# Layer-phase work split between Vector and Pool, later-gather schedule, and the queue that issues the first x0 replica loads

A Trainium2 kernel in raw Bass, reviewed for correctness before it was run.

## The reference

~~~python
import numpy as np
import jax
import jax.numpy as jnp
def _softmax(x, axis=-1):
    return jax.nn.softmax(x, axis=axis)
def _gelu(x):
    return jax.nn.gelu(x, approximate=True)
def _silu(x):
    return jax.nn.silu(x)
def _sigmoid(x):
    return jax.nn.sigmoid(x)
def _layernorm(x, axis=-1, eps=1e-05):
    m = jnp.mean(x, axis=axis, keepdims=True)
    v = jnp.var(x, axis=axis, keepdims=True)
    return (x - m) / jnp.sqrt(v + eps)
def _scatter_add(tgt, idx, src, axis=0):
    return tgt.at[idx].add(src)
def _segment_sum(src, seg, n):
    return jax.ops.segment_sum(src, seg, n)
kernel_name = 'mk_dlrm_tower_d1_rec_r8_d7619b'
def setup_inputs(seed: int=0):
    np.random.seed(seed)
    _w = jnp.asarray
    def _rec_inputs():
        import jax
        import jax.numpy as jnp
        _tk = jax.random.key(seed)
        dense_ctx = jax.random.normal(jax.random.fold_in(_tk, 190), (1024, 16), jnp.float32)
        ids = jnp.stack([jax.random.randint(jax.random.fold_in(_tk, 200 + f), (1024,), 0, v, jnp.int32) for f, v in enumerate([1000, 1250, 1000, 125000, 1250, 125000, 1000, 1250, 1250, 125000, 12500, 12500, 125000, 1250, 125000, 125000, 12500, 1250, 1000, 12500, 12500, 1250, 1000, 1250, 1000, 1250, 1000, 1250, 12500, 1250, 1000, 1250])], axis=1)
        tbl_0 = 0.05 * jax.random.normal(jax.random.fold_in(_tk, 500 + 0), (1000, 16), jnp.float32)
        tbl_1 = 0.05 * jax.random.normal(jax.random.fold_in(_tk, 500 + 1), (1250, 16), jnp.float32)
        tbl_2 = 0.05 * jax.random.normal(jax.random.fold_in(_tk, 500 + 2), (1000, 16), jnp.float32)
        tbl_3 = 0.05 * jax.random.normal(jax.random.fold_in(_tk, 500 + 3), (125000, 16), jnp.float32)
        tbl_4 = 0.05 * jax.random.normal(jax.random.fold_in(_tk, 500 + 4), (1250, 16), jnp.float32)
        tbl_5 = 0.05 * jax.random.normal(jax.random.fold_in(_tk, 500 + 5), (125000, 16), jnp.float32)
        tbl_6 = 0.05 * jax.random.normal(jax.random.fold_in(_tk, 500 + 6), (1000, 16), jnp.float32)
        tbl_7 = 0.05 * jax.random.normal(jax.random.fold_in(_tk, 500 + 7), (1250, 16), jnp.float32)
        tbl_8 = 0.05 * jax.random.normal(jax.random.fold_in(_tk, 500 + 8), (1250, 16), jnp.float32)
        tbl_9 = 0.05 * jax.random.normal(jax.random.fold_in(_tk, 500 + 9), (125000, 16), jnp.float32)
        tbl_10 = 0.05 * jax.random.normal(jax.random.fold_in(_tk, 500 + 10), (12500, 16), jnp.float32)
        tbl_11 = 0.05 * jax.random.normal(jax.random.fold_in(_tk, 500 + 11), (12500, 16), jnp.float32)
        tbl_12 = 0.05 * jax.random.normal(jax.random.fold_in(_tk, 500 + 12), (125000, 16), jnp.float32)
        tbl_13 = 0.05 * jax.random.normal(jax.random.fold_in(_tk, 500 + 13), (1250, 16), jnp.float32)
        tbl_14 = 0.05 * jax.random.normal(jax.random.fold_in(_tk, 500 + 14), (125000, 16), jnp.float32)
        tbl_15 = 0.05 * jax.random.normal(jax.random.fold_in(_tk, 500 + 15), (125000, 16), jnp.float32)
        tbl_16 = 0.05 * jax.random.normal(jax.random.fold_in(_tk, 500 + 16), (12500, 16), jnp.float32)
        tbl_17 = 0.05 * jax.random.normal(jax.random.fold_in(_tk, 500 + 17), (1250, 16), jnp.float32)
        tbl_18 = 0.05 * jax.random.normal(jax.random.fold_in(_tk, 500 + 18), (1000, 16), jnp.float32)
        tbl_19 = 0.05 * jax.random.normal(jax.random.fold_in(_tk, 500 + 19), (12500, 16), jnp.float32)
        tbl_20 = 0.05 * jax.random.normal(jax.random.fold_in(_tk, 500 + 20), (12500, 16), jnp.float32)
        tbl_21 = 0.05 * jax.random.normal(jax.random.fold_in(_tk, 500 + 21), (1250, 16), jnp.float32)
        tbl_22 = 0.05 * jax.random.normal(jax.random.fold_in(_tk, 500 + 22), (1000, 16), jnp.float32)
        tbl_23 = 0.05 * jax.random.normal(jax.random.fold_in(_tk, 500 + 23), (1250, 16), jnp.float32)
        tbl_24 = 0.05 * jax.random.normal(jax.random.fold_in(_tk, 500 + 24), (1000, 16), jnp.float32)
        tbl_25 = 0.05 * jax.random.normal(jax.random.fold_in(_tk, 500 + 25), (1250, 16), jnp.float32)
        tbl_26 = 0.05 * jax.random.normal(jax.random.fold_in(_tk, 500 + 26), (1000, 16), jnp.float32)
        tbl_27 = 0.05 * jax.random.normal(jax.random.fold_in(_tk, 500 + 27), (1250, 16), jnp.float32)
        tbl_28 = 0.05 * jax.random.normal(jax.random.fold_in(_tk, 500 + 28), (12500, 16), jnp.float32)
        tbl_29 = 0.05 * jax.random.normal(jax.random.fold_in(_tk, 500 + 29), (1250, 16), jnp.float32)
        tbl_30 = 0.05 * jax.random.normal(jax.random.fold_in(_tk, 500 + 30), (1000, 16), jnp.float32)
        tbl_31 = 0.05 * jax.random.normal(jax.random.fold_in(_tk, 500 + 31), (1250, 16), jnp.float32)
        _rk = jax.random.fold_in(_tk, 7)
        W_top1 = 0.0693375 * jax.random.normal(jax.random.fold_in(_tk, 801), (208, 512), jnp.float32)
        W_top2 = 0.0441942 * jax.random.normal(jax.random.fold_in(_tk, 802), (512, 256), jnp.float32)
        W_top3 = 0.0625 * jax.random.normal(jax.random.fold_in(_tk, 803), (256, 1), jnp.float32)
        b_top1 = jnp.zeros((512,), jnp.float32)
        b_top2 = jnp.zeros((256,), jnp.float32)
        return (dense_ctx, ids, tbl_0, tbl_1, tbl_2, tbl_3, tbl_4, tbl_5, tbl_6, tbl_7, tbl_8, tbl_9, tbl_10, tbl_11, tbl_12, tbl_13, tbl_14, tbl_15, tbl_16, tbl_17, tbl_18, tbl_19, tbl_20, tbl_21, tbl_22, tbl_23, tbl_24, tbl_25, tbl_26, tbl_27, tbl_28, tbl_29, tbl_30, tbl_31, W_top1, b_top1, W_top2, b_top2, W_top3)
    dense_ctx, ids, tbl_0, tbl_1, tbl_2, tbl_3, tbl_4, tbl_5, tbl_6, tbl_7, tbl_8, tbl_9, tbl_10, tbl_11, tbl_12, tbl_13, tbl_14, tbl_15, tbl_16, tbl_17, tbl_18, tbl_19, tbl_20, tbl_21, tbl_22, tbl_23, tbl_24, tbl_25, tbl_26, tbl_27, tbl_28, tbl_29, tbl_30, tbl_31, W_top1, b_top1, W_top2, b_top2, W_top3 = _rec_inputs()
    def _L0_rec_setup():
        import jax, jax.numpy as jnp
        import numpy as np
        B, M, D = (2048, 32, 16)
        LAYERS = [64, 64, 64]
        key = jax.random.key(seed)
        ks = jax.random.split(key, 4)
        inp = {'embeddings': jax.random.normal(ks[0], (B, M, D), dtype=jnp.float32)}
        hk_1 = M
        for i, hk in enumerate(LAYERS):
            scale = (2.0 / (M * hk_1 + hk)) ** 0.5
            inp[f'W{i}'] = jax.random.normal(ks[i + 1], (M, hk_1, hk), dtype=jnp.float32) * scale
            hk_1 = hk
        return inp
    _L0_rec_all = _L0_rec_setup()
    _L0_rec_in = {k: v for k, v in _L0_rec_all.items() if k in ('W0', 'W1', 'W2')}
    del _L0_rec_all
    return {'dense_ctx': dense_ctx, 'ids': ids, 'tbl_0': tbl_0, 'tbl_1': tbl_1, 'tbl_2': tbl_2, 'tbl_3': tbl_3, 'tbl_4': tbl_4, 'tbl_5': tbl_5, 'tbl_6': tbl_6, 'tbl_7': tbl_7, 'tbl_8': tbl_8, 'tbl_9': tbl_9, 'tbl_10': tbl_10, 'tbl_11': tbl_11, 'tbl_12': tbl_12, 'tbl_13': tbl_13, 'tbl_14': tbl_14, 'tbl_15': tbl_15, 'tbl_16': tbl_16, 'tbl_17': tbl_17, 'tbl_18': tbl_18, 'tbl_19': tbl_19, 'tbl_20': tbl_20, 'tbl_21': tbl_21, 'tbl_22': tbl_22, 'tbl_23': tbl_23, 'tbl_24': tbl_24, 'tbl_25': tbl_25, 'tbl_26': tbl_26, 'tbl_27': tbl_27, 'tbl_28': tbl_28, 'tbl_29': tbl_29, 'tbl_30': tbl_30, 'tbl_31': tbl_31, 'W_top1': W_top1, 'b_top1': b_top1, 'W_top2': W_top2, 'b_top2': b_top2, 'W_top3': W_top3, 'L0_rec_W0': _L0_rec_in['W0'], 'L0_rec_W1': _L0_rec_in['W1'], 'L0_rec_W2': _L0_rec_in['W2']}
def reference(dense_ctx, ids, tbl_0, tbl_1, tbl_2, tbl_3, tbl_4, tbl_5, tbl_6, tbl_7, tbl_8, tbl_9, tbl_10, tbl_11, tbl_12, tbl_13, tbl_14, tbl_15, tbl_16, tbl_17, tbl_18, tbl_19, tbl_20, tbl_21, tbl_22, tbl_23, tbl_24, tbl_25, tbl_26, tbl_27, tbl_28, tbl_29, tbl_30, tbl_31, W_top1, b_top1, W_top2, b_top2, W_top3, L0_rec_W0, L0_rec_W1, L0_rec_W2):
    import jax
    import jax.numpy as jnp
    def _L0_rec_ref(embeddings, W0, W1, W2):
        import jax, jax.numpy as jnp
        import numpy as np
        B, M, D = (2048, 32, 16)
        LAYERS = [64, 64, 64]
        x0 = embeddings
        xk = x0
        outs = []
        for W in (W0, W1, W2):
            xk = jax.nn.relu(jnp.einsum('bmd,bhd,mhk->bkd', x0, xk, W))
            outs.append(jnp.sum(xk, axis=2))
        return jnp.concatenate(outs, axis=1)
    e = jnp.stack([tbl_0[ids[:, 0]], tbl_1[ids[:, 1]], tbl_2[ids[:, 2]], tbl_3[ids[:, 3]], tbl_4[ids[:, 4]], tbl_5[ids[:, 5]], tbl_6[ids[:, 6]], tbl_7[ids[:, 7]], tbl_8[ids[:, 8]], tbl_9[ids[:, 9]], tbl_10[ids[:, 10]], tbl_11[ids[:, 11]], tbl_12[ids[:, 12]], tbl_13[ids[:, 13]], tbl_14[ids[:, 14]], tbl_15[ids[:, 15]], tbl_16[ids[:, 16]], tbl_17[ids[:, 17]], tbl_18[ids[:, 18]], tbl_19[ids[:, 19]], tbl_20[ids[:, 20]], tbl_21[ids[:, 21]], tbl_22[ids[:, 22]], tbl_23[ids[:, 23]], tbl_24[ids[:, 24]], tbl_25[ids[:, 25]], tbl_26[ids[:, 26]], tbl_27[ids[:, 27]], tbl_28[ids[:, 28]], tbl_29[ids[:, 29]], tbl_30[ids[:, 30]], tbl_31[ids[:, 31]]], axis=1)
    z = _L0_rec_ref(e, L0_rec_W0, L0_rec_W1, L0_rec_W2)
    z = z.reshape(z.shape[0], -1)
    h = jnp.concatenate([z, dense_ctx], axis=1)
    h = jnp.maximum(h @ W_top1 + b_top1, 0.0)
    h = jnp.maximum(h @ W_top2 + b_top2, 0.0)
    y = h @ W_top3
    return y
_drawn_inputs = setup_inputs
def setup_inputs(seed=0):
    import zlib
    import numpy as np
    out = dict(_drawn_inputs(seed))
    spreads = {'b_top1': (0.0, 2.0), 'b_top2': (0.0, 0.8)}
    factors = {'tbl_0': 8.0,
     'tbl_1': 8.0,
     'tbl_2': 8.0,
     'tbl_3': 8.0,
     'tbl_4': 8.0,
     'tbl_5': 8.0,
     'tbl_6': 8.0,
     'tbl_7': 8.0,
     'tbl_8': 8.0,
     'tbl_9': 8.0,
     'tbl_10': 8.0,
     'tbl_11': 8.0,
     'tbl_12': 8.0,
     'tbl_13': 8.0,
     'tbl_14': 8.0,
     'tbl_15': 8.0,
     'tbl_16': 8.0,
     'tbl_17': 8.0,
     'tbl_18': 8.0,
     'tbl_19': 8.0,
     'tbl_20': 8.0,
     'tbl_21': 8.0,
     'tbl_22': 8.0,
     'tbl_23': 8.0,
     'tbl_24': 8.0,
     'tbl_25': 8.0,
     'tbl_26': 8.0,
     'tbl_27': 8.0,
     'tbl_28': 8.0,
     'tbl_29': 8.0,
     'tbl_30': 8.0,
     'tbl_31': 8.0,
     'L0_rec_W0': 3.544,
     'L0_rec_W1': 8.0,
     'L0_rec_W2': 8.0,
     'dense_ctx': 7.172}
    for name, (base, spread) in spreads.items():
        noise = np.random.default_rng([zlib.crc32(name.encode()), seed]).standard_normal(out[name].shape)
        drawn = base * np.exp(spread * noise) if base else spread * noise
        out[name] = jnp.asarray(drawn.astype(out[name].dtype))
    for name, factor in factors.items():
        out[name] = (out[name] * factor).astype(out[name].dtype)
    return out
~~~

## The kernel before

This version failed with a semaphore race:

~~~text
SemaphoreRace: Activation (I-3993) increments semaphore 116:saved_first from 32 to 48 and is not ordered after SP (I-80)'s wait for it >= 32, which can be met by SP (I-74) (incremented it to 16), SP (I-75) (incremented it to 32) and also by SP (I-75) (incremented it to 32) and this update: on hardware the wait may pass after either.
~~~

Parts that the change does not touch are left out, as marked.

~~~python
from contextlib import ExitStack
import numpy as np
import concourse.bass as bass
from concourse import mybir
F32 = mybir.dt.float32
I32 = mybir.dt.int32
BF16 = mybir.dt.bfloat16
ALU = mybir.AluOpType
ACT = mybir.ActivationFunctionType
AX_X = mybir.AxisListType.X
B, M, D = 1024, 32, 16
H = 64
P = 128
NT = B // P
SIDES, BLOCKS, ROWS = 2, 2, 32
COLS = ROWS * D
WIDE = BLOCKS * COLS
TILES = M * H // P
TILES0 = 16 * M // P
F1, F2 = 512, 256
NCTX = 16
PARTS = 3
K3 = H + NCTX
A, Bs = 0, 1
QUADS, Q = 4, 32
SLOTS = M // QUADS
TURNS = 2
V, W, X = range(3)
ROTATIONS = np.array([[1, 2, 3, 4], [6, 9, 11, 14], [12, 13, 15, 16]])
GROUPS = 16
PER_GROUP = P // GROUPS
X_ROWS = M + M // 2
PITCH = B * D + 1088
E_SHIFT = (2, 3)
LAYER0 = ((0, 0, 0), (1, 0, 1), (2, 1, 2), (3, 1, 1))
LAYER0_FIRST = ((0, 0, 0), (2, 1, 2), (1, 0, 1), (3, 1, 1))
X0_GROUPS = 3
WRAP = SLOTS
PHASES = [(0, 0, A), (0, 1, A), (0, 0, Bs), (0, 2, A), (0, 1, Bs)]
for _i in range(NT):
    PHASES += [(_i, 2, A)] if _i > 0 else []
    PHASES += [(_i + 1, 0, A)] if _i + 1 < NT else []
    PHASES += [(_i, 2, Bs)]
    if _i + 1 < NT:
        PHASES += [(_i + 1, 0, Bs), (_i + 1, 1, A), (_i + 1, 1, Bs)]
NUMBER = {ph: n for n, ph in enumerate(PHASES)}
def pool_share(i, layer, side):
    if layer == 0:
        return 0
    if i == 0:
        return 4
    if i == NT - 1 or (i == NT - 2 and layer == 2):
        return 5
    return {(1, A): 4, (1, Bs): 4, (2, A): 3, (2, Bs): 2}[layer, side]
POOL_AT = {0: (), 2: (5, 10), 3: (4, 8, 11), 4: (3, 6, 9, 11), 5: (2, 4, 6, 8, 10)}
LATE_AT = (5, 7, 9, 11)
def tile_of(turn, slot):
    return turn * SLOTS + slot % 2 * (SLOTS // 2) + slot // 2
def steps_of(i, layer, side):
    if layer == 0:
        return [("dve", tile, bank, sb) for tile, bank, sb in (LAYER0_FIRST if (i, side) == (0, A) else LAYER0)]
    share = pool_share(i, layer, side)
    dve = [("dve", tile_of(turn, s), turn, s) for turn in range(TURNS)
           for s in range(SLOTS - share if turn == 0 else SLOTS)]
    pool = [("pool", tile_of(0, s), 0, s) for s in range(SLOTS - share, SLOTS)]
    out = []
    for k, step in enumerate(dve):
        at = POOL_AT[share] if (i, layer) != (0, 1) or side else LATE_AT
        while pool and at[share - len(pool)] == k:
            out.append(pool.pop(0))
        out.append(step)
    return out
STEPS = [steps_of(*ph) for ph in PHASES]
STEP_ENDS = np.cumsum([len(s) for s in STEPS]).tolist()
DVE_STEPS = [(n, k) for n, s in enumerate(STEPS) for k, step in enumerate(s) if step[0] == "dve"]
POOL_STEPS = [(n, k) for n, s in enumerate(STEPS) for k, step in enumerate(s) if step[0] == "pool"]
DVE_COUNT = {nk: c + 1 for c, nk in enumerate(DVE_STEPS)}
POOL_COUNT = {nk: c + 1 for c, nk in enumerate(POOL_STEPS)}
def step_count(n, k):
    return STEP_ENDS[n] - len(STEPS[n]) + k + 1
def last_use(n, bank):
    return max(DVE_COUNT[n, k] for k, step in enumerate(STEPS[n]) if step[0] == "dve" and step[2] == bank)
def slot_users(i, side, slot, who, count):
    return max([count[n, k] for layer in (1, 2) for n in [NUMBER[i, layer, side]]
                for k, step in enumerate(STEPS[n]) if step[0] == who and step[3] == slot], default=0)
RING, POOL_RING, ACCS, OUTS = 6, 4, 3, 2
IN_PHASE = {(0, 1, A): 0, (0, 2, A): 6, (0, 1, Bs): 6, (0, 2, Bs): 6, (1, 1, A): 7, (1, 1, Bs): 7}
EARLY = 20
def later_gathers():
    queue = [(j, m) for j in range(2, NT) for m in range(M)]
    out = {}
    at = 0
    for i, layer, side in PHASES:
        count = {0: 0, 1: (M - EARLY) // 2, 2: EARLY // 2}[layer]
        count = IN_PHASE.get((i, layer, side), 0 if i == 0 else count)
        out[i, layer, side] = queue[at:at + count]
        at += count
    return out
LATER = later_gathers()
SUM_ROWS = [(layer, side) for layer in range(3) for side in range(SIDES)]
LAST_IN3 = Bs * BLOCKS * ROWS
SUMS = {}
for _n, _ph in enumerate(PHASES[:-1]):
    SUMS.setdefault(next(m for m in range(_n + 1, len(PHASES)) if PHASES[m][1]), []).append(_ph)
def sums_after(n, k):
    at = {1: (8,), 2: (7, 9)}[len(SUMS[n])] if n in SUMS else ()
    return [SUMS[n][at.index(k)]] if k in at else []
SUMMED = [ph for n in sorted(SUMS) for ph in SUMS[n]] + [PHASES[-1]]
H1_AT, H2_AT, Y_AT = (1, Bs, 12), (2, A, 6), (2, A, 13)
PICKED = (((0, 2), (6, 24)), ((18, 22, 26, 30),), ((4, 8), (1,)), ((7, 17, 27),), ((13, 21, 29),), ((23, 25), (31,)))
PICKS = [(0, g) for g in range(6)] + [(1, g) for g in range(4)]
LINES, PER_LINE = 125, (8, 10)
MOST = max(PER_LINE)
WHOLE = 1.5 * 2 ** 23
SPREAD_AT = (0, 1, 2, 3, 0, 1, 4, 4, 4, 4)
ACC_AT = (0, 1, 2, 0, 1, 2, 1, 2, 1, 2)
HOTS = 3
PICKED_EVEN = 3
def earlier_user(banks, q):
    return max([k + 1 for k in range(q) if banks[k] == banks[q]], default=0)
ALL_PICKED = sorted(m for group in PICKED for run in group for m in run)
GATHERED = [[m for m in range(M) if m not in [t for j, g in PICKS if j == i for run in PICKED[g] for t in run]]
            for i in range(NT)]
FIRST_GATHERS = [[m for m in GATHERED[0] if m % 2 == odd] for odd in range(2)]
FIRST_SAVES = 4
W0_LOADS = 12
LOADED_BY_ACT = (0, 2, 18, 22, 4, 8, 7, 13, 23, 25)
N_TOP_LOADS = 6
TURNED = ((0, 0, A),)
def build(nc, ids, ctx_t, tables, sel, ident, w0a, w0b, w0d, w1, w2, wt1, bt1, wt2, bt2, wt3, out):
    with ExitStack() as stack:
        def sb(name, shape, dt=F32):
            return stack.enter_context(nc.sbuf_tensor(name, shape, dt))
        def sem(name):
            return stack.enter_context(nc.semaphore(name))
        w0_sb = sb("w0_sb", [P, TILES0, H])
        w0d_sb = sb("w0d_sb", [P, H])
        w1_sb = sb("w1_sb", [P, TILES, H])
        w2_sb = sb("w2_sb", [P, TILES, H])
        wt1_sb = sb("wt1_sb", [P, 2, F1])
        wt2_sb = sb("wt2_sb", [P, F1 // P, F2])
        wt3_sb = sb("wt3_sb", [P, F2 // P])
        bt1_sb = sb("bt1_sb", [P, F1 // P])
        bt2_sb = sb("bt2_sb", [P, F2 // P])
        idx = sb("idx", [P, NT, M], I32)
        emb = sb("emb", [P, 2, M, D])
        x0rep = sb("x0rep", [P, X0_GROUPS, SLOTS, WIDE])
        lay = sb("lay", [P, SIDES, len(E_SHIFT), WIDE])
        squares = sb("squares", [P, SIDES, WIDE])
        xk_copy = sb("xk_copy", [P, SIDES, WIDE])
        z = sb("z", [P, RING, WIDE])
        z_pool = sb("z_pool", [P, POOL_RING, WIDE])
        quotient = sb("quotient", [P, len(PER_LINE), M])
        line = sb("line", [P, 2, len(PER_LINE), M], BF16)
# ... lines 155 to 169 left out
        y_last = sb("y_last", [1, P])
        flat = x0rep[:, X0_GROUPS - 1].rearrange("p s c -> p (s c)")
        lines_end = len(ALL_PICKED) * MOST * D
        lines = flat[0:LINES, 0:lines_end].rearrange("p (t c) -> p t c", c=MOST * D)
# ... lines 174 to 176 left out
        def per_line(m):
            return tables[m].shape[0] // LINES
        def of_group(g):
            group = [m for run in PICKED[g] for m in run]
            n = per_line(group[0])
            return group, len(group), n, PER_LINE.index(n)
        w0a_sb, w0b_sb = [z[:, n, 0:TILES0 * H].rearrange("p (t k) -> p t k", t=TILES0) for n in range(2)]
        xk = stack.enter_context(nc.psum_tensor("xk", [P, TURNS, WIDE], F32))
        acc = stack.enter_context(nc.psum_tensor("acc", [P, ACCS, COLS], F32))
        top = stack.enter_context(nc.psum_tensor("top", [P, COLS], F32))
        def spread_bank(q):
            k = SPREAD_AT[q]
            return xk[:, k // 2, k % 2 * COLS:(k % 2 + 1) * COLS] if k < 4 else top
        w0ab_in = sem("w0ab_in")
        w0_summed = sem("w0_summed")
# ... lines 192 to 202 left out
        gathered = [sem(f"gathered{e}") for e in range(2)]
        saved_first = sem("saved_first")
        x0_saved = [sem(f"x0_saved{e}") for e in range(2)]
        counted = sem("counted")
# ... lines 207 to 213 left out
        masked = sem("masked")
        picked = sem("picked")
        cleared_out = sem("cleared_out")
        picked_out = sem("picked_out")
        w0d_in = sem("w0d_in")
        ctx_in = sem("ctx_in")
        lay_in = [[sem(f"lay_in{side}_{n}") for n in range(len(E_SHIFT))] for side in range(SIDES)]
        rows_turned = sem("rows_turned")
        rows_copied = sem("rows_copied")
        rows_in = [sem(f"rows_in{side}") for side in range(SIDES)]
        x0_in = [[sem(f"x0_in{g}_{s}") for s in range(SLOTS)] for g in range(X0_GROUPS)]
        squares_ready = sem("squares_ready")
        xk_copied = sem("xk_copied")
        xk_ready = [sem(f"xk_ready{turn}") for turn in range(TURNS)]
        half_filled = sem("half_filled")
        z_ready = sem("z_ready")
        z_pool_ready = sem("z_pool_ready")
        step_done = sem("step_done")
        acc_taken = sem("acc_taken")
        reduced = sem("reduced")
        cleared = sem("cleared")
        inputs_in = sem("inputs_in")
        unit_ready = sem("unit_ready")
        unit_taken = sem("unit_taken")
        y_out = sem("y_out")
        last_out = sem("last_out")
        last_summed = sem("last_summed")
        last_in12 = sem("last_in12")
        last_in3_act = sem("last_in3_act")
        last_in3_dve = sem("last_in3_dve")
        last_h1_made = sem("last_h1_made")
        last_h1_act = sem("last_h1_act")
        last_h1_dve = sem("last_h1_dve")
        last_h2_made = sem("last_h2_made")
        last_h2_act = sem("last_h2_act")
        last_h2_dve = sem("last_h2_dve")
        last_y_made = sem("last_y_made")
        last_y_taken = sem("last_y_taken")
        x0_rows = nc.dram_tensor("x0_rows", (X_ROWS, PITCH), F32)
        w0_twice = nc.dram_tensor("w0_twice", (P // M, 2, M * TILES0 * H), F32).ap()
        w1_wrap = nc.dram_tensor("w1_wrap", (P, WRAP, H), F32)
        w2_wrap = nc.dram_tensor("w2_wrap", (P, WRAP, H), F32)
        block = stack.enter_context(nc.Block())
        def lays_before(i, side):
            return sum((j, 0, side) not in TURNED for j in range(i + 1))
        def copied_before(n):
            return sum(PHASES[m][1] < 2 for m in range(n + 1))
        def load_w0(queue, lo, hi):
            here_by = [0 * ROTATIONS[V], 0 * ROTATIONS[W], ROTATIONS[V], 0 * ROTATIONS[X]]
            there_by = [ROTATIONS[V], ROTATIONS[W], ROTATIONS[W], ROTATIONS[X]]
            for t, q in [divmod(n, P // M) for n in range(lo, hi)]:
                shift = int(there_by[t][q] - here_by[t][q])
                r = (shift - 1) // 2
                first = 0 if shift % 2 == 0 else 1
                start = int(first - here_by[t][q]) % M
                rows = w0_twice[q].rearrange("n (r t k) -> (n r) t k", r=M, t=TILES0)[start:start + M, t, :]
                tiles = w0_sb[r::PER_GROUP, 0:TILES0:TILES0 - 1, :] if shift % 2 == 0 else w0_sb[r::PER_GROUP, 1:3, :]
                queue.dma_start(tiles, rows.rearrange("(g e) k -> g e k", e=2)).then_inc(w0_in, 16)
        def make_wrap(queue, wrap, src, done):
            for at, t in ((0, TILES - WRAP // 2), (WRAP // 2, 0)):
                queue.dma_start(bass.AP(wrap, at * H, [[WRAP * H, P], [1, WRAP // 2 * H]]),
                                src[:, t:t + WRAP // 2, :].rearrange("p t k -> p (t k)")).then_inc(done, 16)
        def columns(i, side):
            return (i * SIDES + side) * WIDE
        def load_x0(queue, i, side, slot):
            g = (i * SIDES + side) % X0_GROUPS
            src = bass.AP(x0_rows, slot * PITCH + columns(i, side),
                          [[2 * PITCH, GROUPS], [0, PER_GROUP], [1, WIDE]])
            queue.dma_start(x0rep[:, g, slot, :], src).then_inc(x0_in[g][slot], 16)
        def save_first(queue, odd):
            queue.wait_ge(gathered_first[odd], 16 * len(FIRST_GATHERS[odd]))
            queue.wait_ge(picked_out, PICKED_EVEN if odd == 0 else len(PICKED))
            for lo, hi, row in ((0, M, odd), (0, X_ROWS - M, M + odd)):
                dst = bass.AP(x0_rows, row * PITCH, [[D, P], [2 * PITCH, (hi - lo) // 2], [1, D]])
                queue.dma_start(dst, emb[:, 0, lo + odd:hi:2, :]).then_inc(saved_first, 16)
        def load_lines(queue, by_act, g):
            for m in of_group(g)[0]:
                if (m in LOADED_BY_ACT) == by_act:
                    queue.dma_start(lines[:, ALL_PICKED.index(m), 0:per_line(m) * D],
                                    tables[m].rearrange("(p j) d -> p (j d)", p=LINES)).then_inc(lines_in[g], 16)
        @block.sync
        def _(sp):
            sp.dma_start(idx[:, 0, :], ids[0:P, :]).then_inc(idx_first_in, 16)
            load_lines(sp, False, 0)
            for dst, src in ((w0a_sb, w0a), (w0b_sb, w0b)):
                sp.dma_start(dst, src).then_inc(w0ab_in, 16)
            sp.dma_start(idx[:, 1, :], ids[P:2 * P, :]).then_inc(idx_second_in, 16)
            load_lines(sp, False, 1)
            sp.wait_ge(w0_summed, 2)
            for n in range(2):
                sp.dma_start(w0_twice[:, n, :].rearrange("q (r t k) -> q r t k", r=M, t=TILES0), w0a_sb).then_inc(w0_twice_in, 16)
            for g in range(2, len(PICKED)):
                load_lines(sp, False, g)
            make_wrap(sp, w1_wrap, w1, w1_wrap_in)
            sp.dma_start(idx[:, 2:NT, :], ids[2 * P:B, :].rearrange("(t p) m -> p t m", p=P)).then_inc(idx_in, 16)
            def save_x0(i, lo, hi, row, done):
                dst = bass.AP(x0_rows, row * PITCH + i * P * D, [[D, P], [PITCH, hi - lo], [1, D]])
                sp.dma_start(dst, emb[:, i % 2, lo:hi, :]).then_inc(done, 16)
            def load_lay(i, side, n):
                src = bass.AP(x0_rows, E_SHIFT[n] * PITCH + columns(i, side),
                              [[2 * PITCH, GROUPS], [2 * PITCH, PER_GROUP], [1, WIDE]])
                sp.dma_start(lay[:, side, n, :], src).then_inc(lay_in[side][n], 16)
            def load_rows(i, side):
                if i == 0:
                    sp.wait_ge(cleared, 1)
                sp.dma_start(squares[0:M, side, :],
                             bass.AP(x0_rows, columns(i, side), [[PITCH, M], [1, WIDE]])).then_inc(rows_in[side], 16)
            def load_side(i, side):
                if i > 0:
                    sp.wait_ge(step_done, STEP_ENDS[NUMBER[i - 1, 0, side]])
                load_rows(i, side)
                load_lay(i, side, 0)
                if i > 0:
                    load_lay(i, side, 1)
                for slot in range(SLOTS):
                    bi, bs = divmod(i * SIDES + side - X0_GROUPS, SIDES)
                    if bi >= 0:
                        sp.wait_ge(z_ready, slot_users(bi, bs, slot, "dve", DVE_COUNT))
                        used = slot_users(bi, bs, slot, "pool", POOL_COUNT)
                        if used:
                            sp.wait_ge(z_pool_ready, used)
                    load_x0(sp, i, side, slot)
                    if slot == 1 and i == 0:
                        load_lay(i, side, 1)
            save_first(sp, 0)
            sp.wait_ge(w0_twice_in, 32)
            load_w0(sp, W0_LOADS, W0_LOADS + 2)
            sp.wait_ge(saved_first, 32)
            for slot in (0, 2, 4):
                load_x0(sp, 0, A, slot)
            load_w0(sp, W0_LOADS + 2, TILES0 * P // M)
            sp.wait_ge(saved_first, 64)
            load_rows(0, A)
            for slot in (5, 6, 7):
                load_x0(sp, 0, A, slot)
            load_side(0, Bs)
            sp.dma_start(wt1_sb[:, 0, :], wt1[0:P, :]).then_inc(top_in, 16)
            sp.dma_start(wt1_sb[0:K3, 1, :], wt1[P:P + K3, :]).then_inc(top_in, 16)
            sp.dma_start(wt2_sb[:], wt2.rearrange("(t p) n -> p t n", p=P)).then_inc(top_in, 16)
            sp.dma_start(wt3_sb[:], wt3).then_inc(top_in, 16)
            sp.dma_start(bt1_sb[:], bt1).then_inc(top_in, 16)
            sp.dma_start(bt2_sb[:], bt2).then_inc(top_in, 16)
            for i in range(1, NT):
                turn = (i + 1) // 2
                sp.wait_ge(gathered[i % 2], 16 * sum(len(GATHERED[j]) for j in range(i, 0, -2)))
                if i == 1:
                    sp.wait_ge(picked_out, len(PICKS))
                save_x0(i, 0, M, 0, x0_saved[i % 2])
                save_x0(i, 0, X_ROWS - M, M, x0_saved[i % 2])
                sp.wait_ge(x0_saved[i % 2], 32 * turn)
                load_side(i, A)
                load_side(i, Bs)
                if i > 1:
                    sp.wait_ge(unit_taken, 3 * (i - 2) + 3)
                    sp.dma_start(in3[H:K3, :], ctx_t[:, (i - 1) * P:i * P]).then_inc(ctx_in, 16)
                    sp.dma_start(out[i - 2:i - 1, :].rearrange("o p -> p o"), y_sb[:]).then_inc(y_out, 16)
            i = NT
            sp.wait_ge(unit_taken, 3 * (i - 2) + 3)
            sp.dma_start(in3[H:K3, :], ctx_t[:, (i - 1) * P:i * P]).then_inc(ctx_in, 16)
            sp.dma_start(out[i - 2:i - 1, :].rearrange("o p -> p o"), y_sb[:]).then_inc(y_out, 16)
            sp.wait_ge(last_y_taken, 1)
            sp.dma_start(out[NT - 1:NT, :], y_last[:]).then_inc(y_out, 16)
            sp.wait_ge(y_out, 16 * NT)
        @block.gpsimd
        def _(pool):
            def gather(i, m, landed):
                pool.indirect_dma_start(
                    out=emb[:, i % 2, m, :], out_offset=None, in_=tables[m],
                    in_offset=bass.IndirectOffsetOnAxis(ap=idx[:, i, m:m + 1], axis=0),
                ).then_inc(landed, 16)
            pool.iota(ident_f[:], [[1, P]], base=0, channel_multiplier=-1, allow_small_or_imprecise_dtypes=True
                      ).then_inc(counted, 1)
            pool.iota(count_p[:], [[0, 1]], base=0, channel_multiplier=1, allow_small_or_imprecise_dtypes=True
                      ).then_inc(counted, 1)
            pool.iota(count_j[:], [[1, MOST]], base=0, channel_multiplier=0, allow_small_or_imprecise_dtypes=True
                      ).then_inc(counted, 1)
            pool.iota(from_row[:].rearrange("p (g e) -> p g e", e=PER_GROUP), [[1, GROUPS], [1, PER_GROUP]],
                      base=E_SHIFT[0] // 2, channel_multiplier=-1, allow_small_or_imprecise_dtypes=True).then_inc(counted, 1)
            pool.wait_ge(idx_first_in, 16)
            for g, group in enumerate(FIRST_GATHERS):
                for m in group:
                    gather(0, m, gathered_first[g])
            pool.wait_ge(idx_second_in, 16)
            for m in GATHERED[1]:
                gather(1, m, gathered[1])
            def gather_later(j, m):
                if m == 0:
                    if j == 2:
                        pool.wait_ge(idx_in, 16)
                        pool.wait_ge(saved_first, 16 * FIRST_SAVES)
                    else:
                        pool.wait_ge(x0_saved[j % 2], 32 * ((j - 1) // 2))
                gather(j, m, gathered[j % 2])
            for n, (i, layer, side) in enumerate(PHASES):
                if layer == 0:
                    continue
                later = LATER[i, layer, side]
                mine = [k for k, step in enumerate(STEPS[n]) if step[0] == "pool"]
                done = 0
                for c, k in enumerate(mine):
# ... lines 414 to 416 left out
                    done = more
                    slot = STEPS[n][k][3]
                    g = i * SIDES + side
                    pool.wait_ge(x0_in[g % X0_GROUPS][slot], 16 * (g // X0_GROUPS + 1))
                    pool.wait_ge(xk_copied, copied_before(NUMBER[i, layer - 1, side]))
                    count = POOL_COUNT[n, k]
                    if count > POOL_RING:
                        pool.wait_ge(step_done, step_count(*POOL_STEPS[count - 1 - POOL_RING]))
                    pool.tensor_mul(z_pool[:, (count - 1) % POOL_RING, :], x0rep[:, g % X0_GROUPS, slot, :],
                                    xk_copy[:, side, :]).then_inc(z_pool_ready, 1)
        @block.tensor
        def _(pe):
# ... lines 429 to 433 left out
            def columns_of(m, half):
                return slice(m * P + half * H, m * P + (half + 1) * H)
            def make_h1(i):
                if i == 0:
# ... lines 438 to 463 left out
            def make_last():
# ... lines 465 to 481 left out
                for k in range(F1 // P):
                    if k % 2 == 0:
                        pe.wait_ge(last_h1_act, k // 2 + 1)
                    else:
                        pe.wait_ge(last_h1_dve, k // 2 + 1)
                    for m in range(F2 // P):
# ... lines 488 to 517 left out
            def turn_rows(odd):
                pe.wait_ge(gathered_first[odd], 16 * len(FIRST_GATHERS[odd]))
                pe.wait_ge(picked_out, PICKED_EVEN if odd == 0 else len(PICKED))
                if odd:
                    pe.wait_ge(rows_copied, 1)
                else:
                    pe.wait_ge(hot, 4)
                for d in range(D):
# ... lines 526 to 562 left out
            for n, (i, layer, side) in enumerate(PHASES):
                w = {0: w0_sb, 1: w1_sb, 2: w2_sb}[layer]
                bank = acc[:, n % ACCS, :]
                if (i, layer, side) == (0, 2, A):
                    pe.wait_ge(w2_in, 16 * 12)
                if n >= ACCS:
                    pe.wait_ge(acc_taken, n - ACCS + 1)
                else:
                    pe.wait_ge(cleared_out, max(q + 1 for q in range(len(PICKS)) if ACC_AT[q] == n))
                if n == 1:
                    pe.wait_ge(w1_in, 16 * 12)
                for k, (who, tile, _, _) in enumerate(STEPS[n]):
                    if i > 0 and (layer, side, k) == H1_AT:
                        make_h1(i - 1)
                    if i > 0 and (layer, side, k) == H2_AT:
                        make_h2(i - 1)
                    if i > 0 and (layer, side, k) == Y_AT:
                        make_y(i - 1)
                    if who == "pool":
                        src = z_pool[:, (POOL_COUNT[n, k] - 1) % POOL_RING, :]
                        pe.wait_ge(z_pool_ready, POOL_COUNT[n, k])
                    else:
                        src = z[:, (DVE_COUNT[n, k] - 1) % RING, :]
                        pe.wait_ge(z_ready, DVE_COUNT[n, k])
                    last = k == len(STEPS[n]) - 1
                    if layer == 0 and last:
                        pe.wait_ge(squares_ready, i * SIDES + side + 1)
                        for c in range(BLOCKS):
                            pe.matmul(bank[c * H:(c + 1) * H, :], w0d_sb[:],
                                      squares[:, side, c * COLS:(c + 1) * COLS],
                                      start=False, stop=False)
                    for c in range(BLOCKS):
                        mm = pe.matmul(bank[c * H:(c + 1) * H, :], w[:, tile, :], src[:, c * COLS:(c + 1) * COLS],
                                       start=(k == 0), stop=last)
                    mm.then_inc(step_done, 1)
            make_last()
        @block.scalar
        def _(act):
            def load_w(dst, src, tiles, done, pieces):
                half = SLOTS // 2
                for turn, lo, hi, h, t in pieces:
                    for odd in range(2):
                        at = turn * SLOTS + odd * half
                        rows = bass.AP(src, ((odd * H + h) * tiles + t) * H,
                                       [[(PER_GROUP * tiles + 1) * H, hi - lo], [tiles * H, PER_GROUP], [1, half * H]])
                        act.dma_start(dst[lo * PER_GROUP:hi * PER_GROUP, at:at + half, :].rearrange("p t k -> p (t k)"),
                                      rows).then_inc(done, 16)
            STRAIGHT = ((0, 0, 8, 0, 0), (0, 8, 12, 0, 8), (1, 0, 4, Q, 0), (1, 4, 12, 0, 4))
            WRAPPED = ((0, 12, 16, Q, 0), (1, 12, 16, 0, 0))
            def copy_rows(odd):
                act.wait_ge(rows_turned, odd + 1)
                act.activation(lay[0:M // 2, A, odd, :].rearrange("p (b d) -> p b d", d=D),
                               xk[0:M // 2, 1, :].rearrange("p (d b) -> p b d", d=D), ACT.Copy).then_inc(rows_copied, 1)
            for g in range(len(PICKED)):
                load_lines(act, True, g)
            act.wait_ge(cleared, 1)
            act.dma_start(w0d_sb[0:M, :], w0d).then_inc(w0d_in, 16)
            act.wait_ge(w0_twice_in, 32)
            load_w0(act, 0, 8)
            copy_rows(0)
            load_w0(act, 8, W0_LOADS)
            load_w(w1_sb, w1.tensor, TILES, w1_in, STRAIGHT[:2])
            save_first(act, 1)
            copy_rows(1)
            act.wait_ge(saved_first, 64)
            for slot in (1, 3):
                load_x0(act, 0, A, slot)
            load_w(w1_sb, w1.tensor, TILES, w1_in, STRAIGHT[2:])
            def square(i, side):
                act.wait_ge(rows_in[side], 16 * (i + 1))
                of_side = squares[0:M, side, :]
                act.activation(of_side, of_side, ACT.Square).then_inc(squares_ready, 1)
            square(0, A)
            act.wait_ge(w1_wrap_in, 32)
            load_w(w1_sb, w1_wrap, WRAP, w1_in, WRAPPED)
            make_wrap(act, w2_wrap, w2, w2_wrap_in)
            def fill_first(n):
                if PHASES[n] in TURNED:
                    return
                i, layer, side = PHASES[n]
                if layer == 0 and n:
                    square(i, side)
                if n:
                    act.wait_ge(z_ready, last_use(n - 1, 0))
                if layer == 0:
                    act.wait_ge(lay_in[side][0], 16 * lays_before(i, side))
                    src = lay[:, side, 0, :]
                else:
                    act.wait_ge(xk_copied, copied_before(NUMBER[i, layer - 1, side]))
                    src = xk_copy[:, side, :]
                act.activation(xk[:, 0, :], src, ACT.Copy).then_inc(xk_ready[0], 1)
            def fill_first_at_once(n):
                i, layer, side = PHASES[n]
                bank = acc[:, (n - 1) % ACCS, :]
                act.wait_ge(step_done, STEP_ENDS[n - 1])
                for half in range(2):
                    op = act.activation(xk[half * H:(half + 1) * H, 0, 0:COLS], bank[0:H, :], ACT.Relu)
                op.then_inc(xk_ready[0], 1)
            def fill_second(n):
                if PHASES[n] in TURNED:
                    return
                i, layer, side = PHASES[n]
                if n:
                    act.wait_ge(z_ready, last_use(n - 1, 1))
                if layer == 0:
                    act.wait_ge(lay_in[side][1], 16 * lays_before(i, side))
                    act.activation(xk[:, 1, :], lay[:, side, 1, :], ACT.Copy).then_inc(xk_ready[1], 1)
                else:
                    act.wait_ge(xk_copied, copied_before(NUMBER[i, layer - 1, side]))
                    for q in range(QUADS):
                        other = q ^ 1
                        op = act.activation(xk[q * Q:(q + 1) * Q, 1, :],
                                            xk_copy[other * Q:(other + 1) * Q, side, :], ACT.Copy)
                    op.then_inc(xk_ready[1], 1)
            def evacuate(n):
                i, layer, side = PHASES[n]
                bank = acc[:, n % ACCS, :]
                act.wait_ge(step_done, STEP_ENDS[n])
                if n == 0:
                    act.wait_ge(half_filled, 1)
                if layer < 2:
                    for c in range(BLOCKS):
                        for half in range(2):
                            op = act.activation(xk_copy[half * H:(half + 1) * H, side, c * COLS:(c + 1) * COLS],
                                                bank[c * H:(c + 1) * H, :], ACT.Relu)
                    op.then_inc(xk_copied, 1)
                if n >= OUTS:
                    act.wait_ge(reduced, SUMMED.index(PHASES[n - OUTS]) + 1)
                act.activation(layer_out[:, n % OUTS, :], bank, ACT.Relu).then_inc(acc_taken, 1)
            def inputs(i, rows=range(len(SUM_ROWS))):
                if i > 0:
                    act.wait_ge(unit_ready, 3 * (i - 1) + 1)
                for row in rows:
                    layer, side = SUM_ROWS[row]
                    dst = in12[layer * H:(layer + 1) * H, :] if layer < 2 else in3[0:H, :]
                    act.wait_ge(reduced, SUMMED.index((i, layer, side)) + 1)
                    for c in range(BLOCKS):
# ... lines 700 to 725 left out
            for n, (i, layer, side) in enumerate(PHASES):
                short = n > 0 and PHASES[n - 1][1] == 0
                before_top = PHASES[n - 1][0] - 1 if n > 0 and PHASES[n - 1][1:] == H2_AT[:2] else None
                if before_top == -1:
                    before_top = None
                before = n - 1 if not short else 0
                if layer:
                    before = max(before, NUMBER[i, layer - 1, side] + 1)
# ... lines 734 to 745 left out
                if n == 1:
                    act.wait_ge(x0_in[0][SLOTS - 1], 16)
                    load_w(w2_sb, w2.tensor, TILES, w2_in, STRAIGHT)
                    act.wait_ge(w2_wrap_in, 32)
# ... lines 750 to 782 left out
        def _(dve):
            dve.memset(w0d_sb[:], 0.0)
            dve.memset(squares[:], 0.0).then_inc(cleared, 1)
            dve.wait_ge(counted, 4)
            for dst, src in ((ident_b, ident_f), (ident_f, ident_f), (select, from_row)):
                dve.tensor_single_scalar(dst[:], src[:], 0.0, ALU.is_equal).then_inc(constants, 1)
            dve.wait_ge(constants, 3)
            dve.scalar_tensor_tensor(select[:], from_row[:], float(GROUPS), select[:], ALU.is_equal, ALU.add
                                     ).then_inc(constants, 1)
            def split_ids(i):
# ... lines 793 to 811 left out
            def run_of(tile, m):
                return tile[:, m[0]:m[-1] + 1:m[1] - m[0] if len(m) > 1 else 1]
            def find_rows(q):
                i, g = PICKS[q]
# ... lines 816 to 876 left out
            for n, (i, layer, side) in enumerate(PHASES):
                g = i * SIDES + side
                filled = [False, False]
                if n == 1:
                    pick_rows(between[1, 0])
                    dve.wait_ge(step_done, STEP_ENDS[0])
                    for half in range(2):
                        op = dve.tensor_single_scalar(xk[half * H:(half + 1) * H, 0, COLS:WIDE], acc[H:P, 0, :], 0.0, ALU.max)
                    op.then_inc(half_filled, 1)
                    dve.wait_ge(half_filled, 1)
                mine = [(k, step) for k, step in enumerate(STEPS[n]) if step[0] == "dve"]
                for c, (k, (_, _, bank, other)) in enumerate(mine):
# ... lines 889 to 896 left out
                    if layer < 2:
                        dve.wait_ge(x0_in[g % X0_GROUPS][other], 16 * (g // X0_GROUPS + 1))
                    src = x0rep[:, g % X0_GROUPS, other, :]
                    dve.tensor_mul(z[:, (count - 1) % RING, :], xk[:, bank, :], src).then_inc(z_ready, 1)
                    for phase in sums_after(n, c):
                        sum_over_d(phase)
# ... lines 903 to 918 left out
def kernel(**inputs):
# ... lines 920 to 958 left out
    ap = {n: nc.dram_tensor(n, a.shape, mybir.dt.from_np(a.dtype), kind="ExternalInput").ap()
          for n, a in arrays.items()}
    out = nc.dram_tensor("y", (NT, P), F32, kind="ExternalOutput").ap()
    build(nc, ap["ids"], ap["ctx_t"], [ap[f"tbl_{m}"] for m in range(M)], ap["sel"], ap["ident"], ap["w0a"],
          ap["w0b"], ap["w0d"], ap["w1"], ap["w2"], ap["wt1"], ap["bt1"], ap["wt2"], ap["bt2"], ap["wt3"], out)
    r = run_bass_kernel_spmd(nc, [arrays], core_ids=[0])
    return r.results[0]["y"].reshape(B, 1)
~~~

## The change

The change rebalances the first batch tile: Pool takes three products instead of four in every layer-1 and layer-2 phase except the first. The freed Pool time takes more of the gathers for tile 2, so `IN_PHASE` moves gathers from tile 1's phases into tile 0's. The loads of x0 slots 1 and 3 return from the Activation queue to SP, so `load_x0` and `columns` become SP-local helpers and Activation goes straight on to its W1 loads.

~~~diff
--- before.py
+++ after.py
@@ -47,9 +47,9 @@
 def pool_share(i, layer, side):
     if layer == 0:
         return 0
     if i == 0:
-        return 4
+        return 4 if (layer, side) == (1, A) else 3
     if i == NT - 1 or (i == NT - 2 and layer == 2):
         return 5
     return {(1, A): 4, (1, Bs): 4, (2, A): 3, (2, Bs): 2}[layer, side]
 POOL_AT = {0: (), 2: (5, 10), 3: (4, 8, 11), 4: (3, 6, 9, 11), 5: (2, 4, 6, 8, 10)}
@@ -83,9 +83,9 @@
 def slot_users(i, side, slot, who, count):
     return max([count[n, k] for layer in (1, 2) for n in [NUMBER[i, layer, side]]
                 for k, step in enumerate(STEPS[n]) if step[0] == who and step[3] == slot], default=0)
 RING, POOL_RING, ACCS, OUTS = 6, 4, 3, 2
-IN_PHASE = {(0, 1, A): 0, (0, 2, A): 6, (0, 1, Bs): 6, (0, 2, Bs): 6, (1, 1, A): 7, (1, 1, Bs): 7}
+IN_PHASE = {(0, 1, A): 0, (0, 2, A): 7, (0, 1, Bs): 7, (0, 2, Bs): 8, (1, 1, A): 5, (1, 1, Bs): 5}
 EARLY = 20
 def later_gathers():
     queue = [(j, m) for j in range(2, NT) for m in range(M)]
     out = {}
@@ -272,15 +272,8 @@
         def make_wrap(queue, wrap, src, done):
             for at, t in ((0, TILES - WRAP // 2), (WRAP // 2, 0)):
                 queue.dma_start(bass.AP(wrap, at * H, [[WRAP * H, P], [1, WRAP // 2 * H]]),
                                 src[:, t:t + WRAP // 2, :].rearrange("p t k -> p (t k)")).then_inc(done, 16)
-        def columns(i, side):
-            return (i * SIDES + side) * WIDE
-        def load_x0(queue, i, side, slot):
-            g = (i * SIDES + side) % X0_GROUPS
-            src = bass.AP(x0_rows, slot * PITCH + columns(i, side),
-                          [[2 * PITCH, GROUPS], [0, PER_GROUP], [1, WIDE]])
-            queue.dma_start(x0rep[:, g, slot, :], src).then_inc(x0_in[g][slot], 16)
         def save_first(queue, odd):
             queue.wait_ge(gathered_first[odd], 16 * len(FIRST_GATHERS[odd]))
             queue.wait_ge(picked_out, PICKED_EVEN if odd == 0 else len(PICKED))
             for lo, hi, row in ((0, M, odd), (0, X_ROWS - M, M + odd)):
@@ -308,8 +301,10 @@
             sp.dma_start(idx[:, 2:NT, :], ids[2 * P:B, :].rearrange("(t p) m -> p t m", p=P)).then_inc(idx_in, 16)
             def save_x0(i, lo, hi, row, done):
                 dst = bass.AP(x0_rows, row * PITCH + i * P * D, [[D, P], [PITCH, hi - lo], [1, D]])
                 sp.dma_start(dst, emb[:, i % 2, lo:hi, :]).then_inc(done, 16)
+            def columns(i, side):
+                return (i * SIDES + side) * WIDE
             def load_lay(i, side, n):
                 src = bass.AP(x0_rows, E_SHIFT[n] * PITCH + columns(i, side),
                               [[2 * PITCH, GROUPS], [2 * PITCH, PER_GROUP], [1, WIDE]])
                 sp.dma_start(lay[:, side, n, :], src).then_inc(lay_in[side][n], 16)
@@ -317,8 +312,13 @@
                 if i == 0:
                     sp.wait_ge(cleared, 1)
                 sp.dma_start(squares[0:M, side, :],
                              bass.AP(x0_rows, columns(i, side), [[PITCH, M], [1, WIDE]])).then_inc(rows_in[side], 16)
+            def load_x0(i, side, slot):
+                g = (i * SIDES + side) % X0_GROUPS
+                src = bass.AP(x0_rows, slot * PITCH + columns(i, side),
+                              [[2 * PITCH, GROUPS], [0, PER_GROUP], [1, WIDE]])
+                sp.dma_start(x0rep[:, g, slot, :], src).then_inc(x0_in[g][slot], 16)
             def load_side(i, side):
                 if i > 0:
                     sp.wait_ge(step_done, STEP_ENDS[NUMBER[i - 1, 0, side]])
                 load_rows(i, side)
@@ -331,22 +331,22 @@
                         sp.wait_ge(z_ready, slot_users(bi, bs, slot, "dve", DVE_COUNT))
                         used = slot_users(bi, bs, slot, "pool", POOL_COUNT)
                         if used:
                             sp.wait_ge(z_pool_ready, used)
-                    load_x0(sp, i, side, slot)
+                    load_x0(i, side, slot)
                     if slot == 1 and i == 0:
                         load_lay(i, side, 1)
             save_first(sp, 0)
             sp.wait_ge(w0_twice_in, 32)
             load_w0(sp, W0_LOADS, W0_LOADS + 2)
             sp.wait_ge(saved_first, 32)
             for slot in (0, 2, 4):
-                load_x0(sp, 0, A, slot)
+                load_x0(0, A, slot)
             load_w0(sp, W0_LOADS + 2, TILES0 * P // M)
             sp.wait_ge(saved_first, 64)
             load_rows(0, A)
-            for slot in (5, 6, 7):
-                load_x0(sp, 0, A, slot)
+            for slot in (1, 3, 5, 6, 7):
+                load_x0(0, A, slot)
             load_side(0, Bs)
             sp.dma_start(wt1_sb[:, 0, :], wt1[0:P, :]).then_inc(top_in, 16)
             sp.dma_start(wt1_sb[0:K3, 1, :], wt1[P:P + K3, :]).then_inc(top_in, 16)
             sp.dma_start(wt2_sb[:], wt2.rearrange("(t p) n -> p t n", p=P)).then_inc(top_in, 16)
@@ -623,11 +623,8 @@
             load_w0(act, 8, W0_LOADS)
             load_w(w1_sb, w1.tensor, TILES, w1_in, STRAIGHT[:2])
             save_first(act, 1)
             copy_rows(1)
-            act.wait_ge(saved_first, 64)
-            for slot in (1, 3):
-                load_x0(act, 0, A, slot)
             load_w(w1_sb, w1.tensor, TILES, w1_in, STRAIGHT[2:])
             def square(i, side):
                 act.wait_ge(rows_in[side], 16 * (i + 1))
                 of_side = squares[0:M, side, :]
~~~

## The check

The check is the build for the chip, then a run in the instruction-level simulator with its race detector on. The run must end, and the outputs must be finite and agree with the reference within bounds. The ways it can end:

A. it passes
B. a data race: two accesses to the same memory (SBUF, PSUM or DRAM) that nothing orders, a PSUM bank conflict among them
C. a semaphore race: a wait that different increments can meet, or an increment or clear that is not ordered with a wait and can change what the wait sees
D. deadlock or hang: instructions wait on each other for ever, whether the build finds the cycle, the simulator stops, or the run times out
E. NaN or inf turns up in an output or on the way
F. wrong values: finite, but they differ from the reference by more than the check allows
G. a read of memory that was never written or still holds another tile's data, or an access out of bounds
H. the build refuses the kernel: no space, an operand or instruction that the hardware rules do not allow, or a check of the builder such as low-precision accumulation
I. the chip stops the program with an error

## The review, before the run

**Least trusted place: `saved_first`.** One semaphore counts saves from two queues. `save_first(sp, 0)` issues two DMAs of +16 from SP, and `save_first(act, 1)` issues two more of +16 from Activation. SP then runs `sp.wait_ge(saved_first, 32)` and loads slots 0, 2 and 4, which need the even rows from SP's own two saves.

The value 32 does not identify those two saves. One SP save plus one Activation save also gives 32, as do both Activation saves. The Trainium skill's DMA page says in-flight DMAs sharing a semaphore can satisfy a wait early, and that completion is not FIFO.

What could order Activation's saves after SP's wait:
- Before them Activation waits on `cleared`, `w0_twice_in >= 32`, `rows_turned >= 1`, `gathered_first[1]` and `picked_out >= 6`.
- `cleared` comes from DVE, and `w0_twice_in` from SP DMAs issued before `save_first(sp, 0)`.
- `gathered_first` comes from Pool, which at that point has waited only on index loads.
- `rows_turned` and `picked_out` come from the first-tile turn and pick work. That work needs gathers, lines and constants. SP issues its line loads before its save.
- No visible wait in this chain needs anything SP issues after the wait for 32.

Activation's 32 to 48 update is therefore unordered with SP's wait. That is the pair named in the previous report. The diff removes Activation's `act.wait_ge(saved_first, 64)` and its two `load_x0` calls, but both come after the Activation saves. It leaves `save_first`, its shared semaphore and the wait for 32 untouched. A semaphore per parity is missing.

**Other `saved_first` waits.** SP's `wait_ge(saved_first, 64)` and Pool's `16 * FIRST_SAVES` = 64 need all four increments, so no subset can meet them. Both are safe.

**x0 loads.** SP now loads slots 0, 2, 4 after 32 and slots 1, 3, 5, 6, 7 after 64. Each slot of group 0 gets one +16 on `x0_in[0][slot]`. Consumers wait for `16 * (g // X0_GROUPS + 1)` = 16, so nothing is loaded twice or missed. Odd slots wait for all saves. Activation's wait on `x0_in[0][SLOTS - 1]` is still fed by SP.

**Scope.** `columns` is defined in the SP block before `load_lay`, `load_rows` and `load_x0`, its visible users. No visible Activation call to `load_x0` remains.

**Pool shares.** `(0, 1, A)` keeps four Pool steps at `LATE_AT`. `(0, 1, Bs)`, `(0, 2, A)` and `(0, 2, Bs)` take three at `POOL_AT[3] = (4, 8, 11)`. Each has 5 + 8 = 13 DVE steps, so all three positions are reached. Every slot is still covered once in turn 0. `STEP_ENDS`, `DVE_COUNT`, `POOL_COUNT`, `slot_users` and `last_use` derive from `STEPS`, so waits follow the new counts. The sum positions 7, 8 and 9 lie below 13.

**Gathers.** The old `IN_PHASE` total is 6+6+6+7+7 = 32. The new one is 7+7+8+5+5 = 32. Tile 2's gathers still end in `(1, 1, Bs)`, so later tiles keep their places. The first later gather still falls in `(0, 2, A)`, behind `saved_first >= 64` and after Pool's four steps of `(0, 1, A)`. Those steps wait on `xk_copied`, which follows PE's early reads of `emb[:, 0]`.

**Rings and deadlock.** `z_pool` reuse waits on the step four Pool products back. `z` and the `acc` banks keep their guards. SP's extra two loads depend only on `saved_first >= 64`, whose Activation half does not wait on later SP work, so no cycle appears.

**Numerics, shapes, uninitialised reads.** Products and accumulation groups are unchanged; only the engine that makes some products and the step order move. No dtype or operand shape changes.

Chances: A 5%, B 2%, C 88%, D 1%, E 0.5%, F 1%, G 1%, H 1%, I 0.5%.

Forecast: C.

## The result

The version failed with a semaphore race.

~~~text
SemaphoreRace: Activation (I-3982) increments semaphore 116:saved_first from 32 to 48 and is not ordered after SP (I-80)'s wait for it >= 32, which can be met by SP (I-74) (incremented it to 16), SP (I-75) (incremented it to 32) and also by SP (I-75) (incremented it to 32) and this update: on hardware the wait may pass after either.
~~~

## The repair

A later version passed the same check. Against the failing version:

~~~diff
--- before.py
+++ after.py
@@ -116,19 +116,18 @@
 ACC_AT = (0, 1, 2, 0, 1, 2, 1, 2, 1, 2)
 HOTS = 3
 PICKED_EVEN = 3
 def earlier_user(banks, q):
     return max([k + 1 for k in range(q) if banks[k] == banks[q]], default=0)
 ALL_PICKED = sorted(m for group in PICKED for run in group for m in run)
 GATHERED = [[m for m in range(M) if m not in [t for j, g in PICKS if j == i for run in PICKED[g] for t in run]]
             for i in range(NT)]
 FIRST_GATHERS = [[m for m in GATHERED[0] if m % 2 == odd] for odd in range(2)]
-FIRST_SAVES = 4
 W0_LOADS = 12
 LOADED_BY_ACT = (0, 2, 18, 22, 4, 8, 7, 13, 23, 25)
 N_TOP_LOADS = 6
 TURNED = ((0, 0, A),)
 def build(nc, ids, ctx_t, tables, sel, ident, w0a, w0b, w0d, w1, w2, wt1, bt1, wt2, bt2, wt3, out):
     with ExitStack() as stack:
         def sb(name, shape, dt=F32):
             return stack.enter_context(nc.sbuf_tensor(name, shape, dt))
         def sem(name):
@@ -195,19 +194,19 @@
         w0_in = sem("w0_in")
         w1_in = sem("w1_in")
         w2_in = sem("w2_in")
         top_in = sem("top_in")
         idx_first_in = sem("idx_first_in")
         idx_second_in = sem("idx_second_in")
         idx_in = sem("idx_in")
         gathered_first = [sem(f"gathered_first{g}") for g in range(len(FIRST_GATHERS))]
         gathered = [sem(f"gathered{e}") for e in range(2)]
-        saved_first = sem("saved_first")
+        saved_first = [sem(f"saved_first{odd}") for odd in range(2)]
         x0_saved = [sem(f"x0_saved{e}") for e in range(2)]
         counted = sem("counted")
         constants = sem("constants")
         quotients = sem("quotients")
         lines_known = sem("lines_known")
         rests_known = sem("rests_known")
         lines_in = [sem(f"lines_in{g}") for g in range(len(PICKED))]
         spread = sem("spread")
         hot = sem("hot")
@@ -272,19 +271,19 @@
         def make_wrap(queue, wrap, src, done):
             for at, t in ((0, TILES - WRAP // 2), (WRAP // 2, 0)):
                 queue.dma_start(bass.AP(wrap, at * H, [[WRAP * H, P], [1, WRAP // 2 * H]]),
                                 src[:, t:t + WRAP // 2, :].rearrange("p t k -> p (t k)")).then_inc(done, 16)
         def save_first(queue, odd):
             queue.wait_ge(gathered_first[odd], 16 * len(FIRST_GATHERS[odd]))
             queue.wait_ge(picked_out, PICKED_EVEN if odd == 0 else len(PICKED))
             for lo, hi, row in ((0, M, odd), (0, X_ROWS - M, M + odd)):
                 dst = bass.AP(x0_rows, row * PITCH, [[D, P], [2 * PITCH, (hi - lo) // 2], [1, D]])
-                queue.dma_start(dst, emb[:, 0, lo + odd:hi:2, :]).then_inc(saved_first, 16)
+                queue.dma_start(dst, emb[:, 0, lo + odd:hi:2, :]).then_inc(saved_first[odd], 16)
         def load_lines(queue, by_act, g):
             for m in of_group(g)[0]:
                 if (m in LOADED_BY_ACT) == by_act:
                     queue.dma_start(lines[:, ALL_PICKED.index(m), 0:per_line(m) * D],
                                     tables[m].rearrange("(p j) d -> p (j d)", p=LINES)).then_inc(lines_in[g], 16)
         @block.sync
         def _(sp):
             sp.dma_start(idx[:, 0, :], ids[0:P, :]).then_inc(idx_first_in, 16)
             load_lines(sp, False, 0)
@@ -332,23 +331,23 @@
                         used = slot_users(bi, bs, slot, "pool", POOL_COUNT)
                         if used:
                             sp.wait_ge(z_pool_ready, used)
                     load_x0(i, side, slot)
                     if slot == 1 and i == 0:
                         load_lay(i, side, 1)
             save_first(sp, 0)
             sp.wait_ge(w0_twice_in, 32)
             load_w0(sp, W0_LOADS, W0_LOADS + 2)
-            sp.wait_ge(saved_first, 32)
+            sp.wait_ge(saved_first[0], 32)
             for slot in (0, 2, 4):
                 load_x0(0, A, slot)
             load_w0(sp, W0_LOADS + 2, TILES0 * P // M)
-            sp.wait_ge(saved_first, 64)
+            sp.wait_ge(saved_first[1], 32)
             load_rows(0, A)
             for slot in (1, 3, 5, 6, 7):
                 load_x0(0, A, slot)
             load_side(0, Bs)
             sp.dma_start(wt1_sb[:, 0, :], wt1[0:P, :]).then_inc(top_in, 16)
             sp.dma_start(wt1_sb[0:K3, 1, :], wt1[P:P + K3, :]).then_inc(top_in, 16)
             sp.dma_start(wt2_sb[:], wt2.rearrange("(t p) n -> p t n", p=P)).then_inc(top_in, 16)
             sp.dma_start(wt3_sb[:], wt3).then_inc(top_in, 16)
             sp.dma_start(bt1_sb[:], bt1).then_inc(top_in, 16)
@@ -394,19 +393,20 @@
                 for m in group:
                     gather(0, m, gathered_first[g])
             pool.wait_ge(idx_second_in, 16)
             for m in GATHERED[1]:
                 gather(1, m, gathered[1])
             def gather_later(j, m):
                 if m == 0:
                     if j == 2:
                         pool.wait_ge(idx_in, 16)
-                        pool.wait_ge(saved_first, 16 * FIRST_SAVES)
+                        for odd in range(2):
+                            pool.wait_ge(saved_first[odd], 32)
                     else:
                         pool.wait_ge(x0_saved[j % 2], 32 * ((j - 1) // 2))
                 gather(j, m, gathered[j % 2])
             for n, (i, layer, side) in enumerate(PHASES):
                 if layer == 0:
                     continue
                 later = LATER[i, layer, side]
                 mine = [k for k, step in enumerate(STEPS[n]) if step[0] == "pool"]
                 done = 0
~~~

## Which parts matter

Each of these was run through the same check:

- the repair without its part at lines 125 to 125 (from `FIRST_SAVES = 4`) of the failing version: passed the check

## Why

**The fault.** Four DMAs add 16 each to one semaphore, `saved_first = sem("saved_first")`. `save_first(sp, 0)` issues two of them from SP and `save_first(act, 1)` issues two from Activation, all through `.then_inc(saved_first, 16)`. The total is 64.

SP then runs `sp.wait_ge(saved_first, 32)` before `for slot in (0, 2, 4): load_x0(0, A, slot)`. The wait is meant to cover SP's own two saves, which write the even rows. The value 32 says only that increments worth 32 have arrived, not from which saves.

**How the message arises.** SP's `save_first` loop has two trips, so I-74 and I-75, the two SP updates to 16 and 32, are its two saves. I-80 is the wait for 32. In the simulated run both SP saves landed first, and Activation's I-3982 then moved the count from 32 to 48.

Nothing makes that Activation update come after I-80. The message names the other way to reach 32: I-75 plus the Activation update, with I-74 still in flight. Activation's save needs `gathered_first[1]`, `picked_out`, and the waits before it in Activation's queue. No printed line in that chain needs anything SP issues after I-80.

The rows show what is at stake. SP's first save writes even rows 0 to 30 and its second writes even rows 32 to 46. Slots 0, 2 and 4 read rows 0–30, 2–32 and 4–34 in steps of 2. If I-74 were late, almost everything those loads read could still be missing.

**The change did not cause it.** The version before failed with the same message except for Activation's instruction number. The diff removes an Activation wait and two x0 loads, but they stood after Activation's saves and could not order those saves after I-80. Why the number moved from I-3993 to I-3982 is not settled.

**What the repair does.** It makes `saved_first` a list of two semaphores, and `save_first` increments `saved_first[odd]`. Each semaphore now gets two increments of 16, 32 in all, and every wait on it asks for 32. No smaller set of increments can meet such a wait.

- `sp.wait_ge(saved_first[0], 32)` now means that SP's two even saves have landed. This is the line that failed.
- `sp.wait_ge(saved_first[1], 32)` replaces the wait for 64. SP has already passed the even wait, so together they still cover all four saves.
- Pool's loop over `saved_first[odd]` keeps its old meaning of all four saves before the gathers for tile 2.

The old waits for 64 were not ambiguous, because 64 needs all four increments. They change only because the semaphore is split. This cures the fault: the wait now names the data it protects.

**What has nothing to do with it.** Removing `FIRST_SAVES = 4` is tidying. The repair without that part passed the check, so the unused constant is harmless. No other part was run alone. The Pool shares, the new `IN_PHASE` counts and the SP-local `load_x0` stay as they were in the passing version.

## On a chip

Yes, it could do harm: SP's wait could pass on one SP save plus one Activation save, and the loads of slots 0, 2 and 4 could then read rows of `x0_rows` not yet written, giving wrong values without an error. This rests on the code and on the Trainium skill's DMA page, which says that completion is not FIFO and that two in-flight DMAs sharing a semaphore can satisfy a wait early, with stale data seen on trn2. No chip run of this kernel is shown, so how often it would happen is unknown.

## The review in hindsight

The review was right in both letter and cause. The deciding step was to list every increment of `saved_first` by queue and ask which subsets reach 32: "One SP save plus one Activation save also gives 32".

It then followed the waits in front of Activation's saves and found none that depends on SP passing its wait. It also placed the deleted `act.wait_ge(saved_first, 64)` after those saves, so removing it could neither cause nor cure the race.

It cleared the waits for 64 because they need the full total, and it named the missing semaphore per parity, which is what the repair adds. Its checks of the Pool shares and of the two `IN_PHASE` sums of 32 agree with the repair leaving those parts alone. No real flaw shows.

## What to carry to other kernels

When several DMAs add to one semaphore, from one queue or from two, list all the increments and ask whether each wait's value can be reached by a different subset. Where a different subset can reach its value, a wait for less than the full total does not say which transfers have landed. Give each group that is waited for separately its own semaphore, so that the wait asks for that semaphore's full count. When a change follows a failed version, check first whether it touches the increments and the wait named in the earlier message.
